# A change to a kernel

A Trainium2 kernel in raw Bass. Each change is traced through the code before it is run; then its result is given, and at the end why.

## The inputs

From the reference program:

~~~python
kernel_name = 'mk_xattn_ffn_d1_seqx_r2_6e24f9'
~~~

The reference program's inputs, by name, type and shape:

~~~text
x: float32 [16, 512, 1024]
ctx_512: float32 [16, 512, 256]
L0_xattn_Wc: float32 [1024, 1024]
L0_xattn_bc: float32 [1024]
L0_ffn_gate_kernel: float32 [1024, 32]
L0_ffn_gate_proj: float32 [32, 1024, 384]
L0_ffn_up_proj: float32 [32, 1024, 384]
L0_ffn_down_proj: float32 [32, 384, 1024]
~~~

## The kernel

This version passes the check below. Parts that the changes do not touch are left out, as marked.

~~~python
import concourse.bass as bass
from concourse import mybir
from contextlib import ExitStack
F32 = mybir.dt.float32
F32R = mybir.dt.float32r
BF16 = mybir.dt.bfloat16
I32 = mybir.dt.int32
U32 = mybir.dt.uint32
ALU = mybir.AluOpType
ACT = mybir.ActivationFunctionType
AX = mybir.AxisListType
P = 128
EPS = 1e-5
TOP_K = 8
HEAD_DIM = 64
GROUP_HEADS = 4
# ... lines 17 to 21 left out
def wait(eng, sem, value):
    if isinstance(value, int) and value <= 0:
        return
    eng.wait_ge(sem, value)
class Chain:
    def __init__(self, eng, sem, before):
        self.eng, self.sem, self.before, self.n = eng, sem, before, 0
    def then(self, instruction):
        instruction.then_inc(self.sem, 1)
        self.n += 1
        self.eng.wait_ge(self.sem, self.before + self.n)
def moe_block(nc, x, ctx_in, Wc, bc, gate_w, gate_proj, up_proj, down_proj, out):
    B, S, D = x.shape
    CD = ctx_in.shape[2]
    E, _, M = gate_proj.shape
    T = B * S
    DC = D // P
    MC = M // P
    TC = ctx_in.shape[1] // P
    SC = S // P
    H = D // HEAD_DIM
    G = H // GROUP_HEADS
    HALF = 512
    NH = D // HALF
    TILES = T // P
# ... lines 47 to 53 left out
    SCHED_COLS = (MOST_TILES + 2 + P - 1) // P
# ... lines 55 to 64 left out
    with top:
        def sb(ctx, name, shape, dt):
            return ctx.enter_context(nc.sbuf_tensor(name, shape, dt))
        def sem(name):
            return top.enter_context(nc.semaphore(name))
        banks = [top.enter_context(nc.psum_tensor(f"bank{n}", [P, 512], F32)) for n in range(8)]
        ident = sb(top, "ident", [P, P], F32)
        slot_base = sb(top, "slot_base", [P, E], F32)
        expert_base = sb(top, "expert_base", [P, E], F32)
        attention_mem = ExitStack()
        with attention_mem:
# ... lines 76 to 78 left out
            before_bf = sb(attention_mem, "before_bf", [P, P], BF16)
            ones_bf = sb(attention_mem, "ones_bf", [P, P], BF16)
            gate_sb = sb(attention_mem, "gate_sb", [P, DC, E], F32)
# ... lines 82 to 84 left out
            setup_stage(nc, sb, sem, banks, Wc, bc, gate_w, xn_dram, table, out, ident, ident_r, before_bf,
                        ones_bf, gate_sb, bias_row, iota_e, token_id, slot_base, expert_base, WcT_hi, WcT_lo,
                        D=D, DC=DC, E=E, T=T, TABLE_ROWS=TABLE_ROWS)
            x_t = [sb(attention_mem, f"x_t{n}", [P, D], F32) for n in range(SC)]
            xn = sb(attention_mem, "xn", [P, D], F32)
            xq = sb(attention_mem, "xq", [P, H, 2, HEAD_DIM], F32R)
            qT = [sb(attention_mem, f"qT{n}", [P, H, P], F32R) for n in range(2)]
# ... lines 92 to 94 left out
            kT_swapped = sb(attention_mem, "kT_swapped", [P, G, 512], F32R)
# ... lines 96 to 104 left out
            x2 = sb(attention_mem, "x2", [P, D], F32)
            xn2 = sb(attention_mem, "xn2", [P, D], F32)
            xn2T = sb(attention_mem, "xn2T", [P, DC, P], F32)
# ... lines 108 to 121 left out
            logits = sb(attention_mem, "logits", [P, E], F32)
# ... lines 123 to 131 left out
            chosen = sb(attention_mem, "chosen", [P, E], BF16)
            pos = sb(attention_mem, "pos", [P, E], F32)
            slot_i = sb(attention_mem, "slot_i", [P, TOP_K], I32)
            entry = sb(attention_mem, "entry", [P, TOP_K, 2], I32)
            S_BANK, PT_BANK, O_BANK, MISC = banks[0:2], banks[2:4], banks[4:6], banks[6:8]
# ... lines 137 to 142 left out
            xn_ready, xq_hi_ready, xq_ready, xbias_ready = sem("xn_ready"), sem("xq_hi_ready"), sem("xq_ready"), sem("xbias_ready")
            qt_done, qt_copied = sem("qt_done"), sem("qt_copied")
            vhi_ready, vlo_ready, kt_done = sem("vhi_ready"), sem("vlo_ready"), sem("kt_done")
            kt_copied, kts_copied = sem("kt_copied"), sem("kts_copied")
            scores_done, max_ready, exp_ready = sem("scores_done"), sem("max_ready"), sem("exp_ready")
            inverse_turned = sem("inverse_turned")
            inverse_stored, inverse_wide, onorm_ready = sem("inverse_stored"), sem("inverse_wide"), sem("onorm_ready")
            inverse_ready = sem("inverse_ready")
# ... lines 151 to 156 stand in the diff
            xt2_done, xt2_copied, router_done, logits_copied = sem("xt2_done"), sem("xt2_copied"), sem("router_done"), sem("logits_copied")
            top_ready, topexp_ready, chosen_ready, rank_done = sem("top_ready"), sem("topexp_ready"), sem("chosen_ready"), sem("rank_done")
            rank_copied, entry_ready = sem("rank_copied"), sem("entry_ready")
            fence = {n: sem(f"fence_{n}") for n in ("dve", "pool", "sp")}
            BACK_STEPS = 12
            AHEAD = 3
# ... lines 163 to 182 stand in the diff
                    else:
                        self.next_b, self.next_s = b + 1, 0
            def all_tiles(eng, tile):
                for s in range(SC):
                    tile(Tile(0, s))
                with eng.Fori(1, B - 1) as b:
                    for s in range(SC):
# ... lines 190 to 202 stand in the diff
                def store(j):
                    sp.wait_ge(x2_ready, 2 * j + 2)
                    sp.dma_start(out[bass.ds(j * P, P), :], x2[:, :]).then_inc(x2_stored, 16)
                    sp.wait_ge(xn2_ready, j + 1)
                    sp.dma_start(xn_dram[bass.ds(j * P, P), :], xn2[:, :]).then_inc(xn2_stored, 16)
                def load_ctx(b):
                    wait(sp, vlo_ready, G * b)
                    sp.dma_start(ctx_sb[:, :, :], ctx_v[:, bass.ds(b, 1), :, :].rearrange("p b c d -> p (b c) d")
                                 ).then_inc(ctx_loaded, 16)
                def load_x(i, s):
                    wait(sp, x2_ready, 2 * (i - SC) + 2)
                    sp.dma_start(x_t[s][:, :], x_rows[bass.ds(i * P, P), :]).then_inc(x_in[s], 16)
                def hold(semaphore, value):
                    sp.wait_ge(semaphore, value)
                    sp.sem_inc(fence["sp"], 1)
# ... lines 218 to 249 left out
            def _(pool):
                def hold(semaphore, value):
                    if isinstance(value, int) and value <= 0:
                        return
                    pool.wait_ge(semaphore, value)
                    pool.sem_inc(fence["pool"], 1)
                def factors(f, mv, scale, chain, before, signal):
# ... lines 257 to 259 left out
                    def step(instruction):
                        nonlocal count
                        instruction.then_inc(chain, 1)
                        count += 1
                        hold(chain, count)
                    step(pool.tensor_scalar(column(VAR), mv[:, 1:2], EPS, None, ALU.add))
                    step(pool.tensor_scalar(column(ROOT).bitcast(I32), column(VAR).bitcast(I32), -0.5, ROOT_SEED, ALU.mult, ALU.add))
                    at, to, grown = ROOT, ROOT2, 1.0
                    for n in range(NEWTON_STEPS):
                        step(pool.tensor_scalar(column(ERR), column(at), column(at), column(VAR), ALU.mult, ALU.mult))
                        step(pool.tensor_scalar(column(to), column(ERR), -3.0 * grown * grown, column(at), ALU.add, ALU.mult))
                        at, to, grown = to, at, -2.0 * grown ** 3
                    pool.tensor_scalar(column(SCALE), column(at), scale / grown, None, ALU.mult).then_inc(signal, 1)
                    pool.tensor_scalar(column(SHIFT), mv[:, 0:1], column(at), -scale / grown, ALU.mult, ALU.mult).then_inc(signal, 1)
                def factors1(i):
# ... lines 275 to 284 stand in the diff
                    hold(xn2_ready, j)
                    factors(ln2, mv2, 1.0, pool2_chain, FACTOR_STEPS * j, ln2_ready)
                def normalise_out(i, g):
                    n = G * i + g
                    hold(osum_ready, 2 * n + 2)
                    hold(inverse_wide, 32 * n + 32)
                    hold(otlo_ready, n)
                    pool.tensor_tensor(o_norm[:, :, :], o_sum[:, :, :], inv_wide[g % 2][:, :, :], ALU.mult
                                       ).then_inc(onorm_ready, 1)
                def scatter(j, ks):
                    if ks[0] == 0:
                        hold(entry_ready, j + 1)
                    for k in ks:
                        pool.indirect_dma_start(
                            out=table, out_offset=bass.IndirectOffsetOnAxis(ap=slot_i[:, k:k + 1], axis=0),
                            in_=entry[:, k, :], in_offset=None, bounds_check=TABLE_ROWS - 1, oob_is_err=True,
# ... lines 301 to 325 stand in the diff
                def normalise1(i, s):
                    act.wait_ge(ln1_ready, 2 * i + 2)
                    wait(act, xq_ready, i)
                    act.activation(xn[:, :], x_t[s][:, :], ACT.Identity, bias=ln1[:, SHIFT:SHIFT + 1], scale=ln1[:, SCALE:SCALE + 1]
                                   ).then_inc(xn_ready, 1)
                def queries_hi(i):
                    act.wait_ge(xn_ready, i + 1)
                    wait(act, qt_done, 4 * i)
                    act.activation(xq[:, :, 0, :], xn[:, :].rearrange("p (h d) -> p h d", d=HEAD_DIM), ACT.Copy
# ... lines 335 to 341 stand in the diff
                    wait(act, pv_done, G * (SC * b - 1) + g + 1)
                    act.activation(v[:, :, g, 0, :], ctx_sb[:, :, g * HEAD_DIM:(g + 1) * HEAD_DIM], ACT.Copy
                                   ).then_inc(vhi_ready, 1)
                def copy_keys(b, g):
                    act.wait_ge(kt_done, G * b + g + 1)
                    act.activation(kT[:, g, :], O_BANK[g % 2][:, :], ACT.Copy).then_inc(kt_copied, 1)
                def exponent(i, h):
                    act.wait_ge(max_ready, H * i + h + 1)
                    wait(act, pt_done, H * i + h - 3)
# ... lines 351 to 354 left out
                def copy_probs_hi(i, h):
                    g, k = divmod(h, GROUP_HEADS)
                    act.wait_ge(pt_done, H * i + h + 1)
                    if k == 0:
                        wait(act, pv_done, G * i + g - 1)
                    act.activation(pT_hi[g % 2][:, :, k, :], PT_BANK[h % 2][:, :].rearrange("p (c t) -> p c t", c=TC),
                                   ACT.Copy).then_inc(pthi_copied, 1)
                def copy_out_low(i, g):
                    act.wait_ge(pv_done, G * i + g + 1)
                    wait(act, osum_ready, 2 * (G * i + g))
# ... lines 365 to 371 stand in the diff
                    act.wait_ge(ln2_ready, 2 * j + 2)
                    wait(act, xn2_stored, 16 * j)
                    wait(act, xt2_done, 2 * j)
                    act.activation(xn2[:, :], x2[:, :], ACT.Identity, bias=ln2[:, SHIFT:SHIFT + 1], scale=ln2[:, SCALE:SCALE + 1]
                                   ).then_inc(xn2_ready, 1)
                def copy_xn2(j, n):
# ... lines 378 to 384 stand in the diff
                    wait(act, entry_ready, j)
                    act.activation(top_e[:, :], top_v[:, :], ACT.Exp, bias=neg_top[:, :], accum_out=top_s[:, :]
                                   ).then_inc(topexp_ready, 1)
                def tile(t):
                    i = t.i
                    for h in range(H):
                        copy_probs_hi(i, h)
                        if h + AHEAD < H:
                            exponent(i, h + AHEAD)
                        elif t.next:
                            exponent(i + 1, h + AHEAD - H)
                        if h in OUT_SUM and (t.back1 or not OUT_SUM[h][0]):
# ... lines 397 to 419 stand in the diff
                queries_hi(0)
                copy_keys(0, 0)
                copy_keys(0, 1)
                for n in range(4):
                    copy_queries(0, 0, n)
# ... lines 425 to 438 stand in the diff
                    dve.bn_stats(bn[:, n, :], rows[:, n * HALF:(n + 1) * HALF]).then_inc(sum_chain, 1)
                    if n == 1:
# ... lines 441 to 443 left out
                def statistics1(i, s, n):
                    if n == 0:
                        dve.wait_ge(x_in[s], (i - s) * (16 // SC) + 16)
                        wait(dve, ln1_ready, 2 * i)
                    statistics(n, ln1_chain, 2 * i, bn1, mv1, x_t[s], stats1)
                def values_lo(b, g):
# ... lines 450 to 460 stand in the diff
                                      ).then_inc(max_ready, 1)
                def invert(i, g):
                    heads = slice(GROUP_HEADS * g, GROUP_HEADS * (g + 1))
                    dve.wait_ge(exp_ready, H * i + GROUP_HEADS * (g + 1))
                    dve.reciprocal(row_inv[:, heads], row_sum[:, heads]).then_inc(inverse_ready, 1)
                    dve.wait_ge(inverse_ready, G * i + g + 1)
                    wait(dve, inverse_stored, 64 * (G * i + g - 1))
# ... lines 468 to 473 left out
                def sum_out(i, g):
                    dve.wait_ge(olow_copied, G * i + g + 1)
                    wait(dve, onorm_ready, G * i + g)
                    for r in range(2):
                        hi, low = (o.rearrange("p (a two t) -> p a two t", two=2, t=P)[:, :, r, :]
                                   for o in (O_BANK[g % 2][0:HEAD_DIM, :], o_low[:, :]))
                        dve.tensor_tensor(o_sum[HEAD_DIM * r:HEAD_DIM * (r + 1), :, :], hi, low, ALU.add).then_inc(osum_ready, 1)
                def split_out_lo(i, g):
                    dve.wait_ge(othi_ready, G * i + g + 1)
                    dve.tensor_tensor(oT_lo[:, 2 * g:2 * g + 2, :], o_norm[:, :, :], oT_hi[:, 2 * g:2 * g + 2, :].bitcast(F32),
                                      ALU.subtract).then_inc(otlo_ready, 1)
                def residual(j, n, s):
                    cols = slice(n * HALF, (n + 1) * HALF)
                    dve.wait_ge(wo_done, NH * j + n + 1)
                    if n == 0:
# ... lines 489 to 495 stand in the diff
                    dve.wait_ge(x2_ready, 2 * j + n + 1)
# ... lines 497 to 503 stand in the diff
                    dve.sem_inc(fence["dve"], 1)
                    chain.then(dve.max(top_v[:, :], logits[:, :]))
                    dve.tensor_scalar(neg_top[:, :], top_v[:, 0:1], -1.0, None, ALU.mult).then_inc(top_ready, 1)
                    chain.then(dve.max_index(top_i[:, :], top_v[:, :], logits[:, :]))
                    chain.then(dve.tensor_copy(top_f[:, :], top_i[:, :]))
                    assert chain.n == 3
                def mark(j):
# ... lines 511 to 532 stand in the diff
                    chain.then(dve.tensor_scalar(token_id[:, :], token_id[:, :], float(P), None, ALU.add))
                    dve.wait_ge(topexp_ready, j + 1)
                    chain.then(dve.reciprocal(top_inv[:, :], top_s[:, :]))
                    chain.then(dve.tensor_scalar(entry[:, :, 1].bitcast(F32), top_e[:, :], top_inv[:, :], None, ALU.mult))
                    dve.sem_inc(entry_ready, 1)
                    assert chain.n == 4
# ... lines 539 to 574 stand in the diff
                            statistics2(i - 1, STATS2.index(h))
                dve.memset(row_inv[:, :], 0.0)
                for n in range(2):
# ... lines 578 to 611 stand in the diff
                    pe.wait_ge(vlo_ready, G * b + g + 1)
                    wait(pe, osum_ready, 2 * (G * (SC * b - 1) + g + 1))
                    for c in range(TC):
                        last = nc.tensor.transpose(O_BANK[g % 2][:, c * P:(c + 1) * P].bitcast(F32R),
                                                   v[:, c, g, :, :].rearrange("p two d -> p (two d)"), ident_r[:, :])
                    last.then_inc(kt_done, 1)
                def scores(b, s, i, h):
                    g = h // GROUP_HEADS
                    if h % 4 == 0:
                        pe.wait_ge(qt_copied, 4 * i + h // 4 + 1)
# ... lines 622 to 628 left out
                def transpose_probs(i, h):
                    pe.wait_ge(exp_ready, H * i + h + 1)
                    wait(pe, ptlo_copied, H * i + h - 1)
                    for c in range(TC):
                        last = nc.tensor.transpose(PT_BANK[h % 2][:, c * P:(c + 1) * P], probs[h % 4][:, c * P:(c + 1) * P],
                                                   ident[:, :])
                    last.then_inc(pt_done, 1)
                def values(b, s, i, g, cs):
                    if cs[0] == 0:
# ... lines 638 to 644 left out
                        if keys is not None:
                            pe.wait_ge(kt_copied, keys)
                            pe.wait_ge(kts_copied, 2 * keys)
                    for c in cs:
                        for p in (pT_hi, pT_lo):
                            last = nc.tensor.matmul(O_BANK[g % 2][:, :], v[:, c, g, :, :].rearrange("p two d -> p (two d)"),
                                                    p[g % 2][:, c, :, :].rearrange("p h t -> p (h t)"),
                                                    start=(c == 0 and p is pT_hi), stop=(c == TC - 1 and p is pT_lo))
# ... lines 653 to 688 stand in the diff
                    for h in range(H):
                        if h + AHEAD < H:
                            scores(t.b, t.s, i, h + AHEAD)
                        elif t.next:
                            scores(t.next_b, t.next_s, i + 1, h + AHEAD - H)
                        transpose_probs(i, h)
                        if h >= 4:
                            values(t.b, t.s, i, h // 4 - 1, (h % 4,))
# ... lines 697 to 716 stand in the diff
                    transpose_queries(0, n)
# ... lines 718 to 731 stand in the diff
                       SCHED_COLS=SCHED_COLS, TABLE_PAD=TABLE_PAD, LEAST_TILES=LEAST_TILES)
        experts_stage(nc, sb, sem, banks, sched_row, tiles_over, xn_dram, table, gate_proj, up_proj, down_v, out,
                      T=T, D=D, DC=DC, M=M, MC=MC, E=E, TABLE_PAD=TABLE_PAD, MOST_TILES=MOST_TILES, LEAST_TILES=LEAST_TILES)
def setup_stage(nc, sb, sem, banks, Wc, bc, gate_w, xn_dram, table, out, ident, ident_r, before_bf, ones_bf, gate_sb,
                bias_row, iota_e, token_id, slot_base, expert_base, WcT_hi, WcT_lo, *, D, DC, E, T, TABLE_ROWS):
# ... lines 737 to 739 left out
    with mem:
# ... lines 741 to 801 left out
        def _(pe):
            pe.wait_ge(ident_made, 1)
            pe.wait_ge(wc_loaded, 16)
            for k, (c, n) in enumerate(GROUPS):
                if k >= 2:
                    pe.wait_ge(wct_lo, k - 1)
                for m in range(4):
                    last = nc.tensor.transpose(banks[k % 2][:, m * P:(m + 1) * P], Wc_sb[:, 4 * n + m, c * P:(c + 1) * P],
                                               ident[:, :])
                last.then_inc(wct_done, 1)
def schedule_stage(nc, sb, sem, slot_base, expert_base, sched_dram, sched_row, tiles_over, *, T, E, SCHED_COLS, TABLE_PAD,
# ... lines 813 to 816 left out
    with mem:
# ... lines 818 to 835 left out
        mark = sb(mem, "mark", [P, 2, E], F32)
        mark0 = sb(mem, "mark0", [P, 2, E], F32)
        index = sb(mem, "index", [P, SCHED_COLS], F32)
# ... lines 839 to 939 left out
def experts_stage(nc, sb, sem, banks, sched_row, tiles_over, xn_dram, table, gate_proj, up_proj, down_v, out, *,
                  T, D, DC, M, MC, E, TABLE_PAD, MOST_TILES, LEAST_TILES):
    Q = SLOT_ROWS // P
    NH = D // 512
    OUT_GROUPS = Q * NH
    QUAD = 32
# ... lines 946 to 952 left out
    with mem:
# ... lines 954 to 973 left out
        D_BANK = (banks[6:8], banks[0:2], banks[2:4], banks[6:8])
# ... lines 975 to 999 left out
            def hold(semaphore, value):
                sp.wait_ge(semaphore, value)
                sp.sem_inc(fence["sp"], 1)
# ... lines 1003 to 1069 left out
            def hold(semaphore, value):
                if isinstance(value, int) and value <= 0:
                    return
                pool.wait_ge(semaphore, value)
                pool.sem_inc(fence["pool"], 1)
# ... lines 1075 to 1086 left out
            def scatter(t):
                hold(entry_kept, 16 * 2 * KQ * (t + 1))
                hold(scattered, 16 * Q * t)
                for q in range(Q):
                    hold(left_ready, Q * t + q + 1)
                    hold(right_ready, Q * t + q + 1)
                    pool.indirect_dma_start(
                        out=out, out_offset=bass.IndirectOffsetOnAxis(ap=entry_now[:, q, 0:1], axis=0),
                        in_=rows_out[:, q, :], in_offset=None, bounds_check=T + SLOT_ROWS - 1, oob_is_err=True,
                        compute_op=ALU.add).then_inc(scattered, 16)
# ... lines 1097 to 1326 left out
def kernel(**inputs):
# ... lines 1328 to 1333 left out
    for name in _INS:
        a = _np.ascontiguousarray(inputs[name])
        arrays[f"in_{name}"] = a
        args.append(nc.dram_tensor(f"in_{name}", a.shape, _mybir.dt.from_np(a.dtype), kind="ExternalInput").ap())
    B, S, D = inputs["x"].shape
# ... lines 1339 to 1342 left out
~~~

## The check

Each version is built for the chip and then run in the instruction-level simulator with its race detector on. The run must end, and the outputs must be finite and agree with the reference within bounds. A version can fail by a data race, a semaphore race, a deadlock, NaN or inf, wrong values, a read of memory that it has not written, or a refusal by the build. The simulator fills memory that was never written with NaN and refuses most reads of bytes that still belong to an earlier tile.

## Change 1, to the kernel above

~~~diff
--- before.py
+++ after.py
@@ -151,6 +151,7 @@
             pt_done, pthi_copied, ptlo_copied = sem("pt_done"), sem("pthi_copied"), sem("ptlo_copied")
             pv_done, olow_copied, osum_ready = sem("pv_done"), sem("olow_copied"), sem("osum_ready")
             othi_ready, otlo_ready = sem("othi_ready"), sem("otlo_ready")
+            out_read = sem("out_read")
             wo_done, x2_ready, back_chain, stats2 = sem("wo_done"), sem("x2_ready"), sem("back_chain"), sem("stats2")
             ln2_chain = sem("ln2_chain")
             pool2_chain, ln2_ready, xn2_ready = sem("pool2_chain"), sem("ln2_ready"), sem("xn2_ready")
@@ -163,20 +164,24 @@
             INVERT = {4 * g + 2: g for g in range(G)}
             OUT_SUM = {0: (1, 2), 4: (1, 3), 8: (0, 0), 12: (0, 1)}
             OUT_SPLIT = {h + 1: back_group for h, back_group in OUT_SUM.items()}
-            PROJECT = {1: ((0, 0, 2),), 2: ((0, 2, 4),), 3: ((0, 4, 6),), 4: ((1, 0, 2),), 5: ((1, 2, 5),),
-                       6: ((0, 6, 8),), 7: ((1, 5, 8),)}
-            NEXT_STATS, NEXT_NORM, NEXT_SPLIT, NEXT_QUERIES = (1, 2), 5, 6, (9, 10, 11, 12)
-            RESIDUAL, STATS2, NORM2, TRANSPOSE2, ROUTER = (7, 8), (8, 9), 12, (13, 14), 15
-            CHOOSE, RANKS, PLACE = (0, 1), 3, (3, 5)
-            SCATTERS = {7: (0,), 8: (1,), 9: (2,), 12: (3,), 13: (4,), 14: (5,), 15: (6, 7)}
-            FIRST_TILE_VALUES, FIRST_TILE_KEYS = {0: 2, 4: 3}, {2: 2, 6: 3}
-            LAST_TILE_VALUES, LAST_TILE_KEYS = {8: 0, 12: 1}, {10: 0, 14: 1}
+            PROJECT = {0: (1, 0, 1, 2), 1: (1, 0, 2, 3), 2: (1, 0, 3, 4), 3: (1, 0, 4, 5), 4: (1, 0, 5, 6), 7: (1, 0, 6, 8),
+                       8: (1, 1, 0, 2), 9: (1, 1, 2, 3), 10: (1, 1, 3, 4), 11: (1, 1, 4, 5), 12: (1, 1, 5, 6), 13: (1, 1, 6, 7),
+                       14: (1, 1, 7, 8), 15: (0, 0, 0, 1)}
+            NEXT_STATS, NEXT_FACTORS, NEXT_NORM, NEXT_SPLIT, NEXT_QUERIES, NEXT_BIAS = (1, 2), 2, 6, 7, (10, 11, 12, 13), 8
+            RESIDUAL, STATS2 = (9, 15), (11, 15)
+            FACTORS2, NORM2, TRANSPOSE2, ROUTER, CHOOSE, MARK, TOP_EXP = 0, 3, (4, 5), 6, 7, (11, 13), 8
+            RANKS, TAKE_RANKS, PLACE, ENTER = 1, 2, 3, 5
+            SCATTERS = {6: 0, 7: 1, 9: 2, 10: 3, 11: 4, 12: 5, 13: 6, 14: 7}
+            VALUES = {0: 2, 4: 3}, {8: 0, 12: 1}
+            KEYS = {1: 2, 5: 3}, {9: 0, 13: 1}
+            LAST = TILES - 1
             class Tile:
                 def __init__(self, b, s):
                     self.b, self.s, self.i = b, s, b * SC + s
                     known = isinstance(b, int)
                     self.back1 = not (known and self.i < 1)
                     self.back2 = not (known and self.i < 2)
+                    self.back3 = not (known and self.i < 3)
                     self.next = not (known and self.i == TILES - 1)
                     if s < SC - 1:
                         self.next_b, self.next_s = b, s + 1
@@ -190,13 +195,19 @@
                         tile(Tile(b, s))
                 for s in range(SC):
                     tile(Tile(B - 1, s))
-            def values_and_keys_at(t, h):
+            def groups_at(t, h, plan):
                 due = []
-                if t.s == 0:
-                    due += [(t.b, plan[h], plan is FIRST_TILE_VALUES) for plan in (FIRST_TILE_VALUES, FIRST_TILE_KEYS) if h in plan]
-                if t.s == SC - 1 and t.next:
-                    due += [(t.b + 1, plan[h], plan is LAST_TILE_VALUES) for plan in (LAST_TILE_VALUES, LAST_TILE_KEYS) if h in plan]
+                if t.s == 0 and h in plan[0]:
+                    due.append((t.b, plan[0][h]))
+                if t.s == SC - 1 and t.next and h in plan[1]:
+                    due.append((t.b + 1, plan[1][h]))
                 return due
+            def is_last(j):
+                return isinstance(j, int) and j == LAST
+            def projected(j, n):
+                return S_BANK[0] if is_last(j) and n == 1 else MISC[n]
+            def turned(j, n):
+                return (S_BANK[1], PT_BANK[0])[n] if is_last(j) else MISC[1]
             block = attention_mem.enter_context(nc.Block())
             @block.sync
             def _(sp):
@@ -275,10 +286,12 @@
                     hold(stats1, i + 1)
                     hold(xn_ready, i)
                     factors(ln1, mv1, HEAD_DIM ** -0.5, pool1_chain, FACTOR_STEPS * i, ln1_ready)
-                def queries_lo(i, s):
+                def queries_lo(i):
                     hold(xq_hi_ready, i + 1)
                     pool.tensor_tensor(xq[:, :, 1, :], xn[:, :].rearrange("p (h d) -> p h d", d=HEAD_DIM),
                                        xq[:, :, 0, :].bitcast(F32), ALU.subtract).then_inc(xq_ready, 1)
+                def add_bias(i, s):
+                    hold(xn_ready, i + 1)
                     pool.tensor_tensor(x_t[s][:, :], x_t[s][:, :], bias_row[:, :], ALU.add).then_inc(xbias_ready, 1)
                 def factors2(j):
                     hold(stats2, j + 1)
@@ -301,25 +314,31 @@
                         ).then_inc(table_written, 16)
                 def tile(t):
                     for h in range(H):
+                        if h in SCATTERS and t.back3:
+                            hold(pthi_copied, H * t.i + h + 1)
+                            scatter(t.i - 3, (SCATTERS[h],))
                         if h in OUT_SUM and (t.back1 or not OUT_SUM[h][0]):
                             normalise_out(t.i - OUT_SUM[h][0], OUT_SUM[h][1])
-                        if h == 2 and t.next:
+                        if h == FACTORS2 and t.back2:
+                            factors2(t.i - 2)
+                        if h == NEXT_FACTORS and t.next:
                             factors1(t.i + 1)
-                        if h == 6 and t.next:
-                            queries_lo(t.i + 1, t.next_s)
-                        if h in SCATTERS and t.back2:
-                            hold(pthi_copied, H * t.i + h + 1)
-                            scatter(t.i - 2, SCATTERS[h])
-                        if h == 10 and t.back1:
-                            factors2(t.i - 1)
+                        if h == NEXT_SPLIT and t.next:
+                            queries_lo(t.i + 1)
+                        if h == NEXT_BIAS and t.next:
+                            add_bias(t.i + 1, t.next_s)
                 factors1(0)
-                queries_lo(0, 0)
+                queries_lo(0)
+                add_bias(0, 0)
                 all_tiles(pool, tile)
                 for g in (G - 2, G - 1):
-                    normalise_out(TILES - 1, g)
-                scatter(TILES - 2, range(TOP_K))
-                factors2(TILES - 1)
-                scatter(TILES - 1, range(TOP_K))
+                    normalise_out(LAST, g)
+                factors2(LAST - 1)
+                scatter(LAST - 2, (0, 1, 2))
+                factors2(LAST)
+                scatter(LAST - 2, range(3, TOP_K))
+                scatter(LAST - 1, range(TOP_K))
+                scatter(LAST, range(TOP_K))
                 pool.wait_ge(table_written, 16 * TOP_K * TILES)
             @block.scalar
             def _(act):
@@ -335,7 +354,7 @@
                                    ).then_inc(xq_hi_ready, 1)
                 def copy_queries(i, s, n):
                     act.wait_ge(qt_done, 4 * i + n + 1)
-                    act.activation(qT[s % 2][:, 4 * n:4 * n + 4, :], MISC[n % 2][:, :].rearrange("p (h t) -> p h t", h=4),
+                    act.activation(qT[s % 2][:, 4 * n:4 * n + 4, :], MISC[0][:, :].rearrange("p (h t) -> p h t", h=4),
                                    ACT.Copy).then_inc(qt_copied, 1)
                 def values_hi(b, g):
                     act.wait_ge(ctx_loaded, 16 * b + 16)
@@ -365,7 +384,9 @@
                     act.activation(o_low[:, :], O_BANK[g % 2][HEAD_DIM:P, :], ACT.Copy).then_inc(olow_copied, 1)
                 def split_out_hi(i, g):
                     act.wait_ge(onorm_ready, G * i + g + 1)
-                    if g == 0:
+                    if g < G - 1:
+                        wait(act, out_read, (G - 1) * (i - 1) + g + 1)
+                    else:
                         wait(act, wo_done, NH * i)
                     act.activation(oT_hi[:, 2 * g:2 * g + 2, :], o_norm[:, :, :], ACT.Copy).then_inc(othi_ready, 1)
                 def normalise2(j):
@@ -378,7 +399,7 @@
                     act.wait_ge(xt2_done, 2 * j + n + 1)
                     if n == 0:
                         wait(act, router_done, j)
-                    act.activation(xn2T[:, 4 * n:4 * n + 4, :], MISC[n][:, :].rearrange("p (c t) -> p c t", c=4),
+                    act.activation(xn2T[:, 4 * n:4 * n + 4, :], turned(j, n)[:, :].rearrange("p (c t) -> p c t", c=4),
                                    ACT.Copy).then_inc(xt2_copied, 1)
                 def top_exponent(j):
                     act.wait_ge(top_ready, j + 1)
@@ -397,23 +418,22 @@
                             copy_out_low(i - OUT_SUM[h][0], OUT_SUM[h][1])
                         if h in OUT_SPLIT and (t.back1 or not OUT_SPLIT[h][0]):
                             split_out_hi(i - OUT_SPLIT[h][0], OUT_SPLIT[h][1])
-                        for b, g, is_values in values_and_keys_at(t, h):
-                            if is_values:
-                                values_hi(b, g)
-                            else:
-                                copy_keys(b, g)
-                        if h == CHOOSE[0] and t.back2:
-                            top_exponent(i - 2)
+                        for b, g in groups_at(t, h, VALUES):
+                            values_hi(b, g)
+                        for b, g in groups_at(t, h - 1, KEYS):
+                            copy_keys(b, g)
+                        if h == NORM2 and t.back2:
+                            normalise2(i - 2)
+                        if h in TRANSPOSE2 and t.back2:
+                            copy_xn2(i - 2, TRANSPOSE2.index(h))
                         if h == NEXT_NORM and t.next:
                             normalise1(i + 1, t.next_s)
                         if h == NEXT_SPLIT and t.next:
                             queries_hi(i + 1)
+                        if h == TOP_EXP and t.back2:
+                            top_exponent(i - 2)
                         if h in NEXT_QUERIES and t.next:
                             copy_queries(i + 1, t.next_s, NEXT_QUERIES.index(h))
-                        if h == NORM2 and t.back1:
-                            normalise2(i - 1)
-                        if h in TRANSPOSE2 and t.back1:
-                            copy_xn2(i - 1, TRANSPOSE2.index(h))
                 values_hi(0, 0)
                 values_hi(0, 1)
                 normalise1(0, 0)
@@ -425,14 +445,15 @@
                 for h in range(AHEAD):
                     exponent(0, h)
                 all_tiles(act, tile)
-                top_exponent(TILES - 2)
                 for g in (G - 2, G - 1):
-                    copy_out_low(TILES - 1, g)
-                    split_out_hi(TILES - 1, g)
-                normalise2(TILES - 1)
-                for n in range(2):
-                    copy_xn2(TILES - 1, n)
-                top_exponent(TILES - 1)
+                    copy_out_low(LAST, g)
+                for g in (G - 2, G - 1):
+                    split_out_hi(LAST, g)
+                for j in (LAST - 1, LAST):
+                    normalise2(j)
+                    for n in range(2):
+                        copy_xn2(j, n)
+                    top_exponent(j)
             @block.vector
             def _(dve):
                 def statistics(n, sum_chain, before, bn, mv, rows, signal):
@@ -450,11 +471,11 @@
                     dve.wait_ge(vhi_ready, G * b + g + 1)
                     dve.tensor_tensor(v[:, :, g, 1, :], ctx_sb[:, :, g * HEAD_DIM:(g + 1) * HEAD_DIM],
                                       v[:, :, g, 0, :].bitcast(F32), ALU.subtract).then_inc(vlo_ready, 1)
-                def copy_keys_swapped(b, g):
+                def copy_keys_swapped(b, g, half):
                     dve.wait_ge(kt_copied, G * b + g + 1)
-                    for to, at in ((0, HEAD_DIM), (HEAD_DIM, 0)):
-                        dve.tensor_copy(kT_swapped[to:to + HEAD_DIM, g, :], O_BANK[g % 2][at:at + HEAD_DIM, :]
-                                        ).then_inc(kts_copied, 1)
+                    to, at = ((0, HEAD_DIM), (HEAD_DIM, 0))[half]
+                    dve.tensor_copy(kT_swapped[to:to + HEAD_DIM, g, :], O_BANK[g % 2][at:at + HEAD_DIM, :]
+                                    ).then_inc(kts_copied, 1)
                 def maximum(i, h):
                     dve.wait_ge(scores_done, H * i + h + 1)
                     dve.tensor_reduce(neg_max[:, h:h + 1], S_BANK[h % 2][:, :], AX.X, ALU.max, negate=True
@@ -489,7 +510,7 @@
                         dve.wait_ge(xbias_ready, j + 1)
                         wait(dve, x2_stored, 16 * j)
                         wait(dve, xn2_ready, j)
-                    dve.tensor_tensor(x2[:, cols], MISC[n][:, :], x_t[s][:, cols], ALU.add).then_inc(x2_ready, 1)
+                    dve.tensor_tensor(x2[:, cols], projected(j, n)[:, :], x_t[s][:, cols], ALU.add).then_inc(x2_ready, 1)
                 def statistics2(j, n):
                     if n == 0:
                         wait(dve, ln2_ready, 2 * j)
@@ -497,7 +518,7 @@
                     statistics(n, ln2_chain, 2 * j, bn2, mv2, x2, stats2)
                 def copy_logits(j):
                     dve.wait_ge(router_done, j + 1)
-                    dve.tensor_copy(logits[:, :], MISC[0][:, 0:E]).then_inc(logits_copied, 1)
+                    dve.tensor_copy(logits[:, :], turned(j, 0)[:, 0:E]).then_inc(logits_copied, 1)
                 def choose(j):
                     chain = Chain(dve, back_chain, BACK_STEPS * j)
                     dve.wait_ge(logits_copied, j + 1)
@@ -511,22 +532,26 @@
                     chain = Chain(dve, back_chain, BACK_STEPS * j + 3)
                     chain.then(dve.tensor_tensor(hot[:, :, :], top_f[:, :].unsqueeze(2).to_broadcast([P, TOP_K, E]),
                                                  iota_e[:, :].unsqueeze(1).to_broadcast([P, TOP_K, E]), ALU.is_equal))
+                    assert chain.n == 1
+                def choice(j):
                     with nc.allow_low_precision(reason="a sum of one 1 at most"):
                         dve.tensor_reduce(chosen[:, :], hot[:, :, :].rearrange("p k e -> p e k"), AX.X, ALU.add
                                           ).then_inc(chosen_ready, 1)
-                    assert chain.n == 1
-                def place(j):
+                def take_ranks(j):
                     chain = Chain(dve, back_chain, BACK_STEPS * j + 4)
                     dve.wait_ge(rank_done, j + 1)
-                    chain.then(dve.tensor_tensor(pos[:, :], MISC[1][:, 0:E], slot_base[:, :], ALU.add))
-                    chain.then(dve.tensor_tensor(slot_base[:, :], MISC[1][:, E:2 * E], slot_base[:, :], ALU.add))
+                    chain.then(dve.tensor_tensor(pos[:, :], turned(j, 0)[:, 0:E], slot_base[:, :], ALU.add))
+                    chain.then(dve.tensor_tensor(slot_base[:, :], turned(j, 0)[:, E:2 * E], slot_base[:, :], ALU.add))
                     dve.sem_inc(rank_copied, 1)
+                    assert chain.n == 2
+                def place(j):
+                    chain = Chain(dve, back_chain, BACK_STEPS * j + 6)
                     chain.then(dve.tensor_tensor(hot_pos[:, :, :], hot[:, :, :],
                                                  pos[:, :].unsqueeze(1).to_broadcast([P, TOP_K, E]), ALU.mult))
                     wait(dve, table_written, 16 * TOP_K * j)
                     with nc.allow_low_precision(reason="one whole number below 2 ** 24 and zeros, summed in float32"):
                         chain.then(dve.tensor_reduce(slot_i[:, :], hot_pos[:, :, :], AX.X, ALU.add))
-                    assert chain.n == 4
+                    assert chain.n == 2
                 def enter(j):
                     chain = Chain(dve, back_chain, BACK_STEPS * j + 8)
                     chain.then(dve.tensor_copy(entry[:, :, 0], token_id[:, :].to_broadcast([P, TOP_K])))
@@ -539,36 +564,40 @@
                 def tile(t):
                     i = t.i
                     for h in range(H):
-                        if h == CHOOSE[0] and t.back2:
-                            copy_logits(i - 2)
                         if h + AHEAD < H:
                             maximum(i, h + AHEAD)
                         elif t.next:
                             maximum(i + 1, h + AHEAD - H)
+                        for b, g in groups_at(t, h - 2, KEYS):
+                            copy_keys_swapped(b, g, 1)
                         if h in INVERT:
                             invert(i, INVERT[h])
-                        if t.back2:
-                            if h == CHOOSE[0]:
-                                choose(i - 2)
-                            if h == CHOOSE[1]:
-                                mark(i - 2)
                         copy_probs_lo(i, h)
                         if h in OUT_SUM and (t.back1 or not OUT_SUM[h][0]):
                             sum_out(i - OUT_SUM[h][0], OUT_SUM[h][1])
                         if h in OUT_SPLIT and (t.back1 or not OUT_SPLIT[h][0]):
                             split_out_lo(i - OUT_SPLIT[h][0], OUT_SPLIT[h][1])
-                        for b, g, is_values in values_and_keys_at(t, h):
-                            if is_values:
-                                values_lo(b, g)
-                            else:
-                                copy_keys_swapped(b, g)
-                        if t.back2:
-                            if h == PLACE[0]:
-                                place(i - 2)
-                            if h == PLACE[1]:
-                                enter(i - 2)
+                        for b, g in groups_at(t, h, VALUES):
+                            values_lo(b, g)
+                        for b, g in groups_at(t, h - 1, KEYS):
+                            copy_keys_swapped(b, g, 0)
+                        if t.back3:
+                            if h == TAKE_RANKS:
+                                take_ranks(i - 3)
+                            if h == PLACE:
+                                place(i - 3)
+                            if h == ENTER:
+                                enter(i - 3)
                         if h in NEXT_STATS and t.next:
                             statistics1(i + 1, t.next_s, NEXT_STATS.index(h))
+                        if t.back2:
+                            if h == CHOOSE:
+                                copy_logits(i - 2)
+                                choose(i - 2)
+                            if h == MARK[0]:
+                                mark(i - 2)
+                            if h == MARK[1]:
+                                choice(i - 2)
                         if t.back1 and h in RESIDUAL:
                             residual(i - 1, RESIDUAL.index(h), (t.s - 1) % SC)
                         if t.back1 and h in STATS2:
@@ -578,34 +607,36 @@
                     statistics1(0, 0, n)
                 values_lo(0, 0)
                 values_lo(0, 1)
-                copy_keys_swapped(0, 0)
-                copy_keys_swapped(0, 1)
+                for g in range(2):
+                    for half in range(2):
+                        copy_keys_swapped(0, g, half)
                 for h in range(AHEAD):
                     maximum(0, h)
                 all_tiles(dve, tile)
-                for step in (copy_logits, choose, mark, place, enter):
-                    step(TILES - 2)
                 for g in (G - 2, G - 1):
-                    sum_out(TILES - 1, g)
-                    split_out_lo(TILES - 1, g)
+                    sum_out(LAST, g)
+                for g in (G - 2, G - 1):
+                    split_out_lo(LAST, g)
+                for step in (take_ranks, place, enter):
+                    step(LAST - 2)
                 for n in range(2):
-                    residual(TILES - 1, n, SC - 1)
-                for n in range(2):
-                    statistics2(TILES - 1, n)
-                for step in (copy_logits, choose, mark, place, enter):
-                    step(TILES - 1)
+                    residual(LAST, n, SC - 1)
+                    statistics2(LAST, n)
+                for j in (LAST - 1, LAST):
+                    for step in (copy_logits, choose, mark, choice, take_ranks, place, enter):
+                        step(j)
             @block.tensor
             def _(pe):
                 def transpose_queries(i, n):
                     pe.wait_ge(xq_ready, i + 1)
-                    if n >= 2:
-                        pe.wait_ge(qt_copied, 4 * i + n - 1)
+                    if n >= 1:
+                        pe.wait_ge(qt_copied, 4 * i + n)
                     elif isinstance(i, int) and i == 1:
-                        pe.wait_ge(qt_copied, n + 3)
+                        pe.wait_ge(qt_copied, 4)
                     else:
-                        wait(pe, x2_ready, 2 * (i - 2) + n + 1)
+                        wait(pe, x2_ready, 2 * (i - 2) + 1)
                     for k in range(4):
-                        last = nc.tensor.transpose(MISC[n % 2][:, k * P:(k + 1) * P].bitcast(F32R),
+                        last = nc.tensor.transpose(MISC[0][:, k * P:(k + 1) * P].bitcast(F32R),
                                                    xq[:, 4 * n + k, :, :].rearrange("p two d -> p (two d)"), ident_r[:, :])
                     last.then_inc(qt_done, 1)
                 def transpose_keys(b, g):
@@ -653,36 +684,45 @@
                     if cs[-1] == TC - 1:
                         last.then_inc(pv_done, 1)
                 def project(j, n, cs):
-                    if cs[0] == 0:
-                        if not (isinstance(j, int) and j == TILES - 1):
-                            pe.wait_ge(qt_copied, 4 * (j + 1) + 3 + n)
-                        wait(pe, (logits_copied, rank_copied)[n], j)
+                    if cs[0] == 0 and n == 0:
+                        if is_last(j):
+                            pe.wait_ge(x2_ready, 2 * (j - 1) + 1)
+                        else:
+                            pe.wait_ge(qt_copied, 4 * (j + 2))
+                    elif cs[0] == 0 and not is_last(j):
+                        wait(pe, logits_copied, j)
                     for c in cs:
                         if c % 2 == 0:
                             pe.wait_ge(otlo_ready, G * j + c // 2 + 1)
                         for o, w in ((oT_hi, WcT_hi), (oT_hi, WcT_lo), (oT_lo, WcT_hi)):
-                            last = nc.tensor.matmul(MISC[n][:, :], o[:, c, :], w[:, c, n * HALF:(n + 1) * HALF],
+                            last = nc.tensor.matmul(projected(j, n)[:, :], o[:, c, :], w[:, c, n * HALF:(n + 1) * HALF],
                                                     start=(c == 0 and w is WcT_hi and o is oT_hi),
                                                     stop=(c == DC - 1 and o is oT_lo))
+                        if n == 1 and c % 2 == 1 and c < DC - 1:
+                            last.then_inc(out_read, 1)
                     if cs[-1] == DC - 1:
                         last.then_inc(wo_done, 1)
                 def transpose_xn2(j, n):
                     pe.wait_ge(xn2_ready, j + 1)
-                    if not (isinstance(j, int) and j >= TILES - 2):
-                        pe.wait_ge(qt_copied, 4 * (j + 2) + 3 + n)
+                    if n == 1 and not is_last(j):
+                        pe.wait_ge(xt2_copied, 2 * j + 1)
+                    elif n == 0 and not is_last(j):
+                        wait(pe, rank_copied, j)
                     for k in range(4):
                         c = 4 * n + k
-                        last = nc.tensor.transpose(MISC[n][:, k * P:(k + 1) * P], xn2[:, c * P:(c + 1) * P], ident[:, :])
+                        last = nc.tensor.transpose(turned(j, n)[:, k * P:(k + 1) * P], xn2[:, c * P:(c + 1) * P], ident[:, :])
                     last.then_inc(xt2_done, 1)
                 def router(j):
                     pe.wait_ge(xt2_copied, 2 * j + 2)
                     for c in range(DC):
-                        last = nc.tensor.matmul(MISC[0][:, 0:E], xn2T[:, c, :], gate_sb[:, c, :], start=(c == 0), stop=(c == DC - 1))
+                        last = nc.tensor.matmul(turned(j, 0)[:, 0:E], xn2T[:, c, :], gate_sb[:, c, :], start=(c == 0), stop=(c == DC - 1))
                     last.then_inc(router_done, 1)
                 def ranks(j):
                     pe.wait_ge(chosen_ready, j + 1)
-                    nc.tensor.matmul(MISC[1][:, 0:E], before_bf[:, :], chosen[:, :], start=True, stop=True)
-                    nc.tensor.matmul(MISC[1][:, E:2 * E], ones_bf[:, :], chosen[:, :], start=True, stop=True
+                    if not (isinstance(j, int) and j >= LAST - 1):
+                        pe.wait_ge(x2_ready, 2 * (j + 1) + 2)
+                    nc.tensor.matmul(turned(j, 0)[:, 0:E], before_bf[:, :], chosen[:, :], start=True, stop=True)
+                    nc.tensor.matmul(turned(j, 0)[:, E:2 * E], ones_bf[:, :], chosen[:, :], start=True, stop=True
                                      ).then_inc(rank_done, 1)
                 def tile(t):
                     i = t.i
@@ -697,20 +737,19 @@
                         elif t.back1:
                             last_b, last_s = (t.b, t.s - 1) if t.s else (t.b - 1, SC - 1)
                             values(last_b, last_s, i - 1, G - 1, (h,))
-                        for b, g, is_values in values_and_keys_at(t, h):
-                            if not is_values:
-                                transpose_keys(b, g)
-                        if h == RANKS and t.back2:
-                            ranks(i - 2)
-                        if t.back1:
-                            for n, c0, c1 in PROJECT.get(h, ()):
-                                project(i - 1, n, list(range(c0, c1)))
+                        for b, g in groups_at(t, h, KEYS):
+                            transpose_keys(b, g)
+                        if h == RANKS and t.back3:
+                            ranks(i - 3)
+                        if h in PROJECT and (t.back1 or not PROJECT[h][0]):
+                            back, n, c0, c1 = PROJECT[h]
+                            project(i - back, n, list(range(c0, c1)))
+                        if h in TRANSPOSE2 and t.back2:
+                            transpose_xn2(i - 2, TRANSPOSE2.index(h))
+                        if h == ROUTER and t.back2:
+                            router(i - 2)
                         if h in NEXT_QUERIES and t.next:
                             transpose_queries(i + 1, NEXT_QUERIES.index(h))
-                        if h in TRANSPOSE2 and t.back1:
-                            transpose_xn2(i - 1, TRANSPOSE2.index(h))
-                        if h == ROUTER and t.back1:
-                            router(i - 1)
                 transpose_keys(0, 0)
                 transpose_keys(0, 1)
                 for n in range(4):
@@ -718,14 +757,19 @@
                 for h in range(AHEAD):
                     scores(0, 0, 0, h)
                 all_tiles(pe, tile)
-                ranks(TILES - 2)
-                values(B - 1, SC - 1, TILES - 1, G - 1, range(TC))
+                values(B - 1, SC - 1, LAST, G - 1, range(TC))
+                ranks(LAST - 2)
+                project(LAST, 0, list(range(1, 4)))
+                project(LAST, 1, list(range(0, 4)))
                 for n in range(NH):
-                    project(TILES - 1, n, list(range(DC)))
-                for n in range(2):
-                    transpose_xn2(TILES - 1, n)
-                router(TILES - 1)
-                ranks(TILES - 1)
+                    project(LAST, n, [4, 5])
+                for n in range(NH):
+                    project(LAST, n, [6, 7])
+                for j in (LAST - 1, LAST):
+                    for n in range(2):
+                        transpose_xn2(j, n)
+                    router(j)
+                    ranks(j)
         sched_row = sb(top, "sched_row", [1, SCHED * SCHED_WORDS], I32)
         tiles_over = sb(top, "tiles_over", [P, 1], I32)
         schedule_stage(nc, sb, sem, slot_base, expert_base, sched_dram, sched_row, tiles_over, T=T, E=E,
~~~

### Trace

1. Hunks in order.
- `out_read` is added.
- New step tables. `project` starts at h=15 of its own tile. `VALUES`, `KEYS`, `LAST` and `back3` are added.
- `groups_at`, `projected` and `turned` are added: the last tile uses `S_BANK[0]`, `S_BANK[1]` and `PT_BANK[0]`; other tiles use `MISC[1]` for xn2, logits and ranks.
- Pool: `add_bias` is split off with `hold(xn_ready, i + 1)`; tile and tail are reordered.
- ACT: queries come from `MISC[0]` only; `split_out_hi` waits on `out_read`; reordered.
- DVE: `copy_keys_swapped` in halves; `choice` and `take_ranks` are split off; reordered.
- PE: new waits in `transpose_queries`, `project`, `transpose_xn2` and `ranks`; reordered.

`range(4)` query groups give H=16, so D=1024, G=4, DC=8, NH=2.

2. `out_read`. It rises at n=1, c=1,3,5: three per j, matching `(G - 1)`. `split_out_hi(i, g)` needs 3(i-1)+g+1, that is `project(i-1, 1)` past chunk 2g+1.
- g=0 is at ACT h=9 of tile i; PE does c=0,1 at h=8.
- g=1 is at ACT h=13; c=3 at PE h=10.
- g=2 is at h=1 of tile i+1; c=5 at PE h=12 of tile i.
- g=3 needs `wo_done` 2i, raised at PE h=14 of tile i.
- For i=0 the values are -2, -1, 0 and are skipped. Inside `Fori`, i ≥ SC keeps them positive.

`oT_lo` is written after `othi_ready`, so it is covered too. Can one matmul get two increments? `c < DC - 1` excludes c=7, where `wo_done` sits. No double increment.

3. `project` inputs. `project(j,0)` c=0 (h=15 of tile j) needs `otlo_ready` 4j+1 (DVE h=9). c=2 needs 4j+2 (h=13). c=4 at h=3 of tile j+1 needs group 2, split at h=1. c=6 at h=7 needs group 3, split at h=5. All are reachable.

4. `MISC[0]`.
- Queries of i+1 are transposed at PE h=10..13, each after `qt_copied` 4i'+n of the previous group.
- n=0 waits for `x2_ready` 2(i'-2)+1, which is `residual(i-1, 0)` at DVE h=9. That needs `wo_done` 2j+1 from PE h=7.
- `project(j,0)` waits for `qt_copied` 4(j+2), all queries of j+1 copied (ACT h=13).
- For the last tile it waits for `residual(LAST-1, 0)`.
- i'=1 waits for `qt_copied` 4.

The accumulation group from h=15 to h=7 has no other writer in that bank.

5. `MISC[1]` in tile i.
- `ranks(i-3)` at h=1 waits for `x2_ready` 2(i-2)+2, from `residual(i-2,1)` at DVE h=15 of tile i-1.
- `take_ranks` at h=2 raises `rank_copied` to i-2.
- `transpose_xn2(i-2,0)` waits for `rank_copied` j=i-2.
- n=1 waits for `xt2_copied` 2j+1, and `router` for 2j+2.
- `copy_logits(i-2)` at DVE h=7 gives `logits_copied` i-1; `project(i-1,1)` at h=8 waits for i-1.

Tile 2: `transpose_xn2(0,0)` skips its wait, but `xn2_ready` 1 follows `stats2`, which follows `residual(0,1)`. The chain is closed.

Does the last loop tile break it? `ranks(LAST-3)` still waits. `ranks(LAST-2)` in the tail waits for `x2_ready` 2·LAST, from `residual(LAST-1,1)` at DVE h=15.

6. Tail banks.
- `project(LAST,1)` writes `S_BANK[0]` with no bank wait. Last readers are `maximum` and `exponent` of head 14. `transpose_probs(LAST,15)` waited for `exp_ready` H·LAST+16, and `exponent` followed `max_ready`. Ordered.
- `ranks(LAST-1)` skips its `x2_ready` wait. It waits for `chosen_ready`, which follows `copy_logits(LAST-1)`, the last `MISC[1]` reader.
- `transpose_xn2(LAST, n)` into `S_BANK[1]` and `PT_BANK[0]` follows `xn2_ready`, downstream of every probs copy.
- `router(LAST)` waits for both copies; `ranks(LAST)` follows `copy_logits(LAST)` through `chosen_ready`.

7. Tail deadlock?
- Pool does `normalise_out` 2, then 3; g=3 holds for `otlo_ready` n, from `split_out_lo(LAST,2)`.
- DVE first does `sum_out` 2, then 3; g=3 needs `onorm_ready` from g=2 and `olow_copied` from g=3.
- ACT `copy_out_low(3)` needs `osum_ready` from g=2 and `pv_done`, which the first PE tail call raises.
- Splits follow: hi 2, lo 2, normalise 3, hi 3, lo 3.
- Pool `factors2(LAST-1)` needs `stats2` from DVE h=15.
- `place(LAST-2)` needs the scatters of LAST-3, done in tile LAST.
- `residual(LAST,0)` needs `xn2_ready` LAST from `normalise2(LAST-1)` and the store of `x2`.
- `factors2(LAST)` follows three scatters needing `enter(LAST-2)`, which precedes the residual on DVE.
- `place(LAST-1)` needs the remaining scatters, after `factors2(LAST)`, whose `stats2` comes earlier on DVE.

No cycle. The sync program, lines 218 to 249, is left out.

8. `back_chain`. Per j: choose 3, mark 1, take_ranks 2, place 2, enter 4, total 12. Issue order on DVE: tile i runs take, place and enter of i-3 at h=2,3,5, then choose and mark of i-2 at h=7,11. So enter(j) precedes choose(j+1), and the counts run on. The tail keeps that order.

`hot` is read by `place(i-3)` (chained) before `mark(i-2)` rewrites it. `choice` reads it after the chained `mark`. The next writer follows `take_ranks`, which waits for `rank_done`, downstream of `chosen_ready`. `chosen` is rewritten after that same wait.

9. Top values. `enter(j)` needs `topexp_ready` j+1 from ACT h=8 of tile j+2. `top_exponent(j)` needs `entry_ready` j from DVE h=5. `choose(j+1)` overwrites `top_v` and `neg_top` after `enter(j)` waited for `topexp_ready`. Covered.

10. Keys in `O_BANK`. Tile s=0: `transpose_keys(b,2)` at PE h=1 waits for `osum_ready` 2(4(i-1)+3), from `sum_out(i-1,2)` at DVE h=0. ACT copies at h=2; DVE copies the halves at h=2 and h=3 after `kt_copied`. `values(i,0)` at PE h=4 has a `kts_copied` 2·keys wait. Does DVE reach h=3 first? Its h=3 `maximum(6)` needs scores from PE h=3, so yes.

g=3 at h=5 needs `sum_out(i-1,3)` at h=4; its halves come at 6 and 7, before values at 8. Steps 9 and 13 behave alike: `osum_ready` 2(4i+g+1) comes at h=8 and h=12. How `keys` is formed is in lines 638 to 644, left out. `kts_copied` still rises two per group, in order.

11. `add_bias(i+1)` writes `x_t` after `xn_ready` i+2, which follows `normalise1` and the statistics. `residual` waits for `xbias_ready`. `queries_lo` at Pool h=7 follows ACT h=7, ahead of PE h=10.

12. `x2` and `xn2`. `residual(i-1,0)` at h=9 needs `xn2_ready` i-1 from ACT h=3 and the store of j-1. `normalise2(j)` needs `xt2_done` 2j from the previous tile and `xn2_stored`. The x2 store needs only h=15 of the previous tile. Scatters of i-3 start at Pool h=6 after `entry_ready` from h=5; `place` of the next tile waits for `table_written`.

13. No fault follows from the printed lines. The riskiest new access is the sharing of `MISC[1]` among ranks, transposes, router and projection, closed by `pe.wait_ge(x2_ready, 2 * (j + 1) + 2)`, `wait(pe, rank_copied, j)` and `wait(pe, logits_copied, j)`. The remaining risk is the unchanged sync order against the later residuals and stores. A pass is forecast.

Verdict before the run: it passes the check (chance of passing: 66 in 100).

### Result

The version passed the check. It also gave the right result on a Trainium2 chip.

## Why change 1 passed

A near version failed with a data race:

~~~text
PsumBankConflict: PSUM bank conflict (core 0): Activation READ(bank4) and the earlier DVE READ(bank4) both use PSUM bank 4, partitions 0-31, and nothing orders them: the earlier instruction is DVE instruction #29 and engine Activation is only synchronized with DVE instructions through #26.
Prior Instruction I-5208 : DVE TensorCopy wait:S[kt_done]>=1 out=[dt.float32r@kT_swapped_set+131072:[[2048, 64], [1, 512]]] in=[dt.float32@bank4_set:[[512, 64], [1, 512]]]  update:S[kts_copied]++1
[cut]
~~~

From that version to this one:

~~~diff
--- before.py
+++ after.py
@@ -473,5 +473,5 @@
                                       v[:, :, g, 0, :].bitcast(F32), ALU.subtract).then_inc(vlo_ready, 1)
                 def copy_keys_swapped(b, g, half):
-                    dve.wait_ge(kt_done, G * b + g + 1)
+                    dve.wait_ge(kt_copied, G * b + g + 1)
                     to, at = ((0, HEAD_DIM), (HEAD_DIM, 0))[half]
                     dve.tensor_copy(kT_swapped[to:to + HEAD_DIM, g, :], O_BANK[g % 2][at:at + HEAD_DIM, :]
~~~

The weakest place was the key bank. `transpose_keys` fills `O_BANK[g % 2]`, which is `banks[4]` for g=0. ScalarE then reads it in `copy_keys`, and VectorE reads it in `copy_keys_swapped`. The deciding rule is in the Trainium skill, "PSUM — Partial Sum Buffer": two engines on one bank and 32-partition quadrant at once collide, even when both only read, and colliding readers mostly get wrong data. The message agrees.

`dve.wait_ge(kt_copied, G * b + g + 1)` keeps it right. ScalarE raises `kt_copied` on its own copy, so both VectorE halves start after that read completes. The line stood before the change, and the split into halves kept it.

The near version waited on `kt_done` there, the signal that `copy_keys` also waits on. That orders both readers after TensorE but not against each other. The message names the VectorE side: I-5208, a TensorCopy from `bank4` into `kT_swapped` with `wait:S[kt_done]>=1`, so b=0, g=0. The Activation read is likely `copy_keys(0, 0)`; that part is cut. ScalarE copies all 128 partitions, so partitions 0-31 overlap. No chip run of the near version is shown.

The new `MISC[1]` sharing holds through the waits on `x2_ready`, `rank_copied`, `xt2_copied` and `logits_copied`, and for `ranks(LAST-1)`, which skips the `x2_ready` wait, through `chosen_ready`.

The trace in hindsight. The forecast was right. Step 10 covered the deciding line, "after `kt_copied`", but never said it separates two reading engines on one bank; step 13 ranked `MISC[1]` riskier.

Step 6 is false at "`copy_logits(LAST-1)`, the last `MISC[1]` reader": `take_ranks(LAST-1)` reads `MISC[1]` afterwards. It is the last reader before `ranks(LAST-1)` writes, so the ordering stands.

Steps 7, 12 and 13 rested on the left-out sync program, step 10 on the left-out `keys`, step 6 on the unseen read in `exponent`. The pass settles these for the check; the chip run gave the right result.

To carry over. When a change splits or moves a ScalarE or VectorE copy out of a PSUM bank that the other engine also reads in the same 32-partition quadrant, check that the second reader is ordered after the first reader's completion, by a wait on its semaphore or through a chain of waits that leads back to it; a shared wait on the TensorE producer alone leaves the two reads unordered.
